# A change to a kernel

A Trainium2 kernel in raw Bass. Each change is traced through the code before it is run; then its result is given, and at the end why.

## The inputs

From the reference program:

~~~python
kernel_name = 'mk_decoder_postln_d1_seqx_r2_33f22c'
~~~

The reference program's inputs, by name, type and shape:

~~~text
x: float32 [8, 100, 512]
ctx_1024: float32 [8, 722, 512]
L0_attn_key: float32 [1024, 4, 512]
L0_attn_value: float32 [1024, 4, 512]
L0_attn_u_w: float32 [1024, 512]
L0_attn_u_b: float32 [1024]
L0_attn_v_w: float32 [1024, 512]
L0_attn_v_b: float32 [1024]
L0_attn_o_w: float32 [512, 1024]
L0_attn_o_b: float32 [512]
L0_attn_pos: float32 [8, 1023]
L0_attn_zero: float32 [8, 1]
L0_attn_neg: float32 [8, 1023]
L0_xattn_Wq: float32 [512, 512]
L0_xattn_bq: float32 [512]
L0_xattn_Wk: float32 [512, 512]
L0_xattn_bk: float32 [512]
L0_xattn_Wv: float32 [512, 512]
L0_xattn_bv: float32 [512]
L0_xattn_Wo: float32 [512, 512]
L0_xattn_bo: float32 [512]
L0_ffn_W1: float32 [8, 2048, 512]
L0_ffn_W2: float32 [8, 512, 2048]
L0_ffn_Wr: float32 [8, 512]
~~~

## The kernel

This version passes the check below. Parts that the changes do not touch are left out, as marked.

~~~python
from collections import namedtuple
import numpy as np
import concourse.bass as bass
from concourse import mybir
F32 = mybir.dt.float32
F32R = mybir.dt.float32r
I32 = mybir.dt.int32
ALU = mybir.AluOpType
ACT = mybir.ActivationFunctionType
AX = mybir.AxisListType.X
P = 128
N, L, D = 8, 100, 512
T = N * L
HT = T // 2
KD = D // P
TILES = -(-T // P)
FULL = T // P
LAST = T - FULL * P
F1 = 2 * D
MH = F1 // P
BS = P // N
AH, AD = 16, 32
HB = AH * L // 2
G4 = AH // 4
E, DFF = 8, 2048
CAPS = (240, 240, 240, 240, 240, 184, 152, 128)
# ... lines 27 to 33 stand in the diff
POS1 = MAX_OVER + 1
STEPS_OVER = -(-(T - min(CAPS)) // CE)
LATE_ROW = [(POS1 + 1) * CE + sum(CAPS[s] for s in LATE[:n]) for n in range(len(LATE))]
ROW_F = LATE_ROW[FINAL]
ROW_L = LATE_ROW[FINAL - 1]
CL = CAPS[LATE[FINAL - 1]]
# ... lines 40 to 46 stand in the diff
EPS = 1e-5
TIE = 1e-37
FIRST_RANKED = TILES - 2
WO_FROM = 3
# ... lines 51 to 54 left out
WARM_ROWS = 12
WARM_FILL = 8
WARM_DRAIN = 4
# ... lines 58 to 66 stand in the diff
FIRST = 12
ORDER = [(1, 0), (1, 1), (2, 0), (1, 2), (2, 1), (1, 3), (2, 2), (2, 3)]
PER = len(ORDER)
EXTRA = 2
FIRST_LOOP = FIRST + PER - 1
TURN = [(1, 0), (2, 3), (1, 1), (2, 0), (1, 2), (2, 1), (1, 3), (2, 2)]
LATE_PIECES = len(LATE) * PER + 1
assert FIRST % RING == 0 and PER % RING == 0
Late = namedtuple("Late", "n")
def rows(t):
    return min(P, T - t * P)
def decoder_layer(nc, x_tok, x_feat, pieces, ffn_pieces, u_b, v_b, o_b, mix_taps, bq, bk, bv_bo,
                  router_w, out):
    routed = nc.dram_tensor("routed", (ROWS, D), F32, kind="Internal").ap()
    expert_out = nc.dram_tensor("expert_out", (ROW_L + 1, D), F32, kind="Internal").ap()
    late_out = nc.dram_tensor("late_out", (CL + 1, D), F32, kind="Internal").ap()
    top = [-(-nc.sbuf_base // 64) * 64]
    def sb(name, shape, dt=F32, offset=None):
        if offset is None:
            offset = top[0]
            top[0] += -(-int(np.prod(shape[1:])) * 4 // 32) * 32
        return nc.alloc_sbuf_tensor_at(name, list(shape), dt, offset=offset)
    FEAT = KD * T * 4
# ... lines 90 to 92 left out
    region_a = top[0]
    xf_hi = sb("xf_hi", [P, KD, T], F32R)
    xf_lo = sb("xf_lo", [P, KD, T], F32R)
    region_b = top[0]
    gated0_hi = sb("gated0_hi", [P, KD, T], F32R)
    gated0_lo = sb("gated0_lo", [P, KD, T], F32R)
    region_c = top[0]
    u_feat = sb("u_feat", [P, KD, T])
    v_tok = sb("v_tok", [P, TILES, 512])
    x = sb("x", [P, TILES, D])
    gated1_hi = sb("gated1_hi", [P, KD, T], F32R, region_a)
    gated1_lo = sb("gated1_lo", [P, KD, T], F32R, region_a + FEAT)
    k_feat = sb("k_feat", [P, KD, T], F32, region_a)
    q_feat = sb("q_feat", [P, KD, T], F32, region_a + FEAT)
    x2_feat = sb("x2_feat", [P, KD, T], F32, region_a)
    squares = sb("squares", [P, TILES, D], F32, region_b)
    diag = sb("diag", [P, T], F32, region_b + TILES * D * 4)
    probs = sb("probs", [L, 2, AH * L], F32, region_b)
    probs_t = sb("probs_t", [L, 2, 2, HB], F32, region_b + 2 * AH * L * 4)
    x_f = sb("x_f", [P, KD, T], F32, region_c)
    x1_hi = sb("x1_hi", [P, KD, T], F32R, region_c)
    x1_lo = sb("x1_lo", [P, KD, T], F32R, region_c + FEAT)
    att_hi = sb("att_hi", [P, KD, T], F32R, region_c)
    att_lo = sb("att_lo", [P, KD, T], F32R, region_c + FEAT)
    moe_top = [region_a]
    def sb_moe(name, shape, dt=F32):
        o = moe_top[0]
        moe_top[0] += int(np.prod(shape[1:])) * 4
        assert moe_top[0] <= region_c
        return sb(name, shape, dt, o)
    xg = sb_moe("xg", [P, CT, D])
    xg_cat = sb_moe("xg_cat", [P, KD, 2, CMAX], F32R)
# ... lines 125 to 137 stand in the diff
    slot0 = sb("slot0", [P, TILES, CMAX], F32R, region_a + FEAT + 2 * TILES * D * 4)
    assert region_a + FEAT + (2 * D + CMAX) * TILES * 4 <= region_c
    v_bias_at = top[0]
    v_bias = sb("v_bias", [P, F1])
    att_bias = sb("att_bias", [P, 2, D], F32, v_bias_at)
    mix_at = top[0]
    mix = sb("mix", [P, MH, P])
    v_att = sb("v_att", [L, 2, D], F32, mix_at)
    o_bias = sb("o_bias", [P, D])
    ident = sb("ident", [P, P])
# ... lines 148 to 150 left out
    before = sb("before", [P, P])
    scale_row = sb("scale_row", [P, T])
    scale_col = sb("scale_col", [P, TILES])
    causal = sb("causal", [L, L])
    zeros = sb("zeros", [P, D])
# ... lines 156 to 183 left out
    slots = sb("slots", [P, CMAX])
# ... lines 185 to 195 left out
    assert top[0] <= nc.sbuf_usable_end, top[0]
    router_top = [region_c]
    def sb_router(name, shape, dt=F32):
        o = router_top[0]
        router_top[0] += -(-int(np.prod(shape[1:])) * 4 // 32) * 32
        assert router_top[0] <= region_c + 2 * FEAT
        return sb(name, shape, dt, o)
# ... lines 203 to 237 left out
    in1 = sb_router("in1", [P, TILES])
    in2 = sb_router("in2", [P, TILES])
    late1 = sb_router("late1", [P, TILES])
# ... lines 241 to 247 stand in the diff
    bank = nc.alloc_psum_tensor("bank", [P, 8, 512], F32)
    def sem(name):
        return nc.alloc_semaphore(name)
# ... lines 251 to 286 left out
    g1_mm, cross_out, h_sum = early_late("g1_mm"), early_late("cross_out"), early_late("h_sum")
    h_act, h_split_hi, h_split = early_late("h_act"), early_late("h_split_hi"), early_late("h_split")
    g2_mm, y_read, y_out = early_late("g2_mm"), early_late("y_read"), early_late("y_out")
    filled, loop_turned, early_out = sem("filled"), sem("loop_turned"), sem("early_out")
# ... lines 291 to 297 stand in the diff
    mean3, ssq_done, std3, rstd3_done, out_done = (sem(s) for s in
                                                   ("mean3", "ssq_done", "std3", "rstd3_done", "out_done"))
# ... lines 300 to 303 left out
    X_PARTS = [(slice(k, k + 1), slice(0, HT)) for k in range(KD)]
    X_PARTS += [(slice(0, KD), slice(HT, 5 * P)), (slice(0, KD), slice(5 * P, T))]
    V0_PART = [slice(512 * k, 512 * (k + 1)) for k in range(KD)]
# ... lines 307 to 319 left out
    def is_first(g):
        return isinstance(g, int) and g == 0
    def after(g):
        return Late(g.n + 1) if isinstance(g, Late) else g + 1
    def cap(g):
        return CAPS[LATE[g.n]] if isinstance(g, Late) else CE
    def parts(c):
        n = -(-c // P)
        return [(s, s * c // n, c // n) for s in range(n)]
    def held(g, behind=0):
        return isinstance(g, Late) and g.n - behind in HELD
    def rows_bank(g):
        return 0 if held(g, 1) else 6
    def signal(pair, g, shift=0):
        return pair[1] if isinstance(g, Late) and g.n >= shift else pair[0]
    def counted(pair, g, per, k, blocks, shift=0):
        if not isinstance(g, Late):
# ... lines 337 to 339 left out
    def piece_slot(g, j):
        return (FIRST + ORDER.index(TURN[j])) % RING if is_first(g) else (FIRST_LOOP + j) % RING
    def piece_count(early, late, g, j, blocks):
        if is_first(g):
            return early, FIRST + ORDER.index(TURN[j]) + 1
        if not isinstance(g, Late):
            return early, g * PER + (FIRST_LOOP - PER + j + 1)
        v = g.n * PER + j - AHEAD + 1
        return (late, v) if v > 0 else (early, blocks * PER + (FIRST_LOOP - PER + AHEAD + v))
    def piece_loaded(g, j):
        slot = piece_slot(g, j)
        if isinstance(g, Late):
            return w_in_late[slot], 16 * ((g.n * PER + j - AHEAD) // RING + 1)
        return w_in[slot], g * (16 * PER // RING) + 16 * ((FIRST_LOOP - PER + j) // RING + 1)
    def step_behind(g, j, blocks):
        which, q = TURN[(j - 1) % PER]
# ... lines 356 to 362 left out
    def rows_out(n):
        return 16 * sum(len(parts(CAPS[LATE[m - 1]] if m else CE)) for m in range(n + 1))
    bc = lambda ap, shape: ap.broadcast_to(list(shape))
    def apart(c):
        return cross[:].rearrange("p b t c -> p (b t c)")[:, 0:KD * c].rearrange("p (j c) -> p j c", j=KD)
    def features(c):
        return y_sb[:].rearrange("p s d -> p (s d)")[:, 0:KD * c].rearrange("p (j c) -> p j c", j=KD)
    def heads8(a, n, r):
        return a[:, n % 2, r * HB:(r + 1) * HB].rearrange("l (h s) -> l h s", s=L)
    with nc.Block() as block:
        @block.sync
        def _(sp):
# ... lines 375 to 379 left out
            def load_x(c):
                ks, cols = X_PARTS[c]
                sp.dma_start(x_f[:, ks, cols], x_feat[:, ks, cols]).then_inc(xt_in[c], 16)
# ... lines 383 to 387 left out
            sp.dma_start(x[0:LAST, FULL, :], x_tok[FULL * P:T]).then_inc(x_in, 16)
# ... lines 389 to 401 left out
            for r0 in range(0, ROWS, P):
                sp.dma_start(routed[r0:r0 + P], zeros[:]).then_inc(zeroed, 16)
# ... lines 404 to 414 left out
            def source(j, mine, behind):
                which, q = TURN[j]
                expert = behind if (which, q) == (2, 3) else mine
                at = ORDER.index((which, q))
# ... lines 419 to 421 left out
            def load_ahead(g, j, from_):
                slot = piece_slot(g, j)
                sp.wait_ge(*piece_count(w_lo, w_lo_late, g, j - RING, blocks))
                sp.dma_start(raw[slot][:], from_).then_inc((w_in_late if isinstance(g, Late) else w_in)[slot], 16)
            def expert_at(pos):
                at = of_block[0:1, pos:pos + 1] if isinstance(pos, int) else of_block[0:1, bass.ds(pos, 1)]
# ... lines 428 to 430 left out
            sp.dma_start(expert_out[ROW_L:ROW_L + 1], zeros[0:1, :]).then_inc(y_out[0], 16)
            sp.dma_start(late_out[CL:CL + 1], zeros[0:1, :]).then_inc(filled, 16)
            for r0 in range(0, POS1 * CE, P):
                sp.dma_start(expert_out[r0:r0 + P], zeros[:]).then_inc(filled, 16)
# ... lines 435 to 458 left out
            for t in range(TILES):
                if t in ON_POOL:
                    sp.wait_ge(out_ready_pool, ON_POOL.index(t) + 1)
# ... lines 462 to 466 left out
        def _(pool):
            pool.memset(ident[:], 0.0).then_inc(consts, 1)
# ... lines 469 to 487 left out
            pool.affine_select(out=valid[:, :, 0], in_=valid[:, :, 0], compare_op=ALU.is_ge, fill=0.0,
                               base=T - 1, pattern=[[-P, TILES]], channel_multiplier=-1).then_inc(consts, 1)
# ... lines 490 to 495 left out
            for s in range(E):
                pool.memset(sizes[:, 0, :, s:s + 1], float(CAPS[s])).then_inc(consts, 1)
# ... lines 498 to 508 left out
            for r, ts in ((P, slice(0, FULL)), (LAST, slice(FULL, TILES))):
                a = x[0:r, ts, :]
                pool.tensor_tensor(a, a, bc(att_bias[0:r, 1:2, :], a.shape), ALU.add).then_inc(res2, 1)
            for n in range(N):
                for r in range(2):
                    pool.wait_ge(s_max, 2 * n + r + 1)
                    s = heads8(probs, n, r)
                    pool.tensor_tensor(s, s, bc(row_max[:, n % 2, 8 * r:8 * r + 8].unsqueeze(2), [L, 8, L]),
                                       ALU.subtract).then_inc(s_sub, 1)
# ... lines 518 to 523 left out
            for i in (FIRST, FIRST + 1):
                pool.wait_ge(w_hi, i + 1)
                pool.tensor_tensor(wlo[i % RING][:], raw[i % RING][:], whi[i % RING][:].bitcast(F32), ALU.subtract)\
# ... lines 527 to 535 left out
            def gather(g):
                pool.wait_ge(*counted(xgt_mm, g, 2, 0, blocks, 1))
                if isinstance(g, Late) and g.n == 1:
                    pool.sem_inc(loop_turned, 1)
                    pool.wait_ge(loop_turned, 1)
                for s, r0, r in parts(cap(g)):
                    at = LATE_ROW[g.n] if isinstance(g, Late) else position(g, blocks) * CE
                    pool.dma_start(xg[0:r, s, :], routed[bass.ds(at + r0, r)]).then_inc(signal(xg_in, g, 1), 16)
# ... lines 544 to 548 left out
            for n in range(1, len(LATE)):
                gather(Late(n))
            pool.wait_ge(y_out[0], blocks * 32 - 16)
            pool.sem_inc(early_out, 1)
            pool.wait_ge(early_out, 1)
            pool.wait_ge(y_out[1], rows_out(FINAL - 1))
            for i, (t, c) in enumerate(PICKS):
                if i == 2 * TILES:
# ... lines 557 to 563 stand in the diff
                    out=pick_buf[i % NPICK][0:rows(t), :], out_offset=None, in_=late_out if c == 2 else expert_out,
                    in_offset=bass.IndirectOffsetOnAxis(ap=(from1, from2, from_l)[c][0:rows(t), t:t + 1], axis=0))\
                    .then_inc(pick_in[i % NPICK], 16)
# ... lines 567 to 572 left out
        def _(act):
            def split_hi(i):
# ... lines 575 to 577 left out
                act.activation(whi[i % RING][:], raw[i % RING][:], ACT.Copy).then_inc(w_hi, 1)
            def x_hi(c):
                ks, cols = X_PARTS[c]
                act.wait_ge(xt_in[c], 16)
                act.activation(xf_hi[:, ks, cols], x_f[:, ks, cols], ACT.Copy).then_inc(xf_hi_done, 1)
            def v_silu(g, t):
                act.wait_ge(v_biased, TILES * g + (V_ORDER.index(t) if g == 0 else t) + 1)
# ... lines 585 to 590 left out
            def gated_hi(g, j):
                act.wait_ge(y_gated, 4 * g + j + 1)
                act.activation((gated1_hi if g else gated0_hi)[:, j, :], u_feat[:, j, :], ACT.Copy)\
                   .then_inc(y_hi, 1)
            for k in range(KD):
                x_hi(k)
                act.wait_ge(v0_in[k] if k < KD - 1 else w_in[0], 16)
                act.activation(whi[0][:, V0_PART[k]], raw[0][:, V0_PART[k]], ACT.Copy).then_inc(v0_hi if k < KD - 1 else w_hi, 1)
# ... lines 599 to 607 left out
            act.activation(scale_col[:], scale_col[:], ACT.Sqrt, scale=1.0 / D)\
# ... lines 609 to 615 left out
            for hf in range(2):
                act.wait_ge(scale_mm, hf + 1)
                act.activation(scale_row[:, hf * HT:(hf + 1) * HT], bank[:, 3 + hf, 0:HT], ACT.Copy)\
# ... lines 619 to 654 left out
            for i in range(8):
                kq(i)
                if i < TILES:
                    r = rows(i)
                    act.wait_ge(x1t_mm, i + 1)
                    act.activation(x1_hi[:, :, i * P:i * P + r],
                                   bank[:, 4 + i % 2, :].rearrange("p (k c) -> p k c", k=KD)[:, :, 0:r],
                                   ACT.Copy).then_inc(x1t_hi, 1)
# ... lines 663 to 671 left out
            def turned(n, r):
# ... lines 673 to 676 left out
                act.activation(probs_t[:, n % 2, r, :].rearrange("s (j c) -> s j c", j=2),
                               bank[0:L, b:b + 2, 0:G4 * L], ACT.Copy).then_inc(pt_done, 1)
# ... lines 679 to 688 left out
            for n in range(N):
# ... lines 690 to 696 left out
                if WO_FROM <= n < WO_FROM + 4:
                    cols = slice((n - WO_FROM) * 512, (n - WO_FROM + 1) * 512)
                    act.wait_ge(w_in[WO % RING], 16 * (WO // RING + 1))
                    act.wait_ge(*released(WO - RING))
                    part = act.activation(whi[WO % RING][:, cols], raw[WO % RING][:, cols], ACT.Copy)
                    if n == WO_FROM + 3:
                        part.then_inc(w_hi, 1)
            split_hi(FIRST)
            split_hi(FIRST + 1)
            def x2_out_of_psum(t):
                r = rows(t)
                act.wait_ge(x2t_mm, t + 1)
                act.activation(x2_feat[:, :, t * P:t * P + r],
                               bank[:, 4 + t % 2, :].rearrange("p (k c) -> p k c", k=KD)[:, :, 0:r],
                               ACT.Copy).then_inc(x2t_done, 1)
# ... lines 712 to 716 left out
            def x2_high(t):
                act.activation(x2_hi[0:rows(t), t, :], x[0:rows(t), t, :], ACT.Copy).then_inc(x2_hi_done, 1)
# ... lines 719 to 742 left out
            def cross_half(g, q, b):
                p, c = 2 * q + b, cap(g)
                act.wait_ge(*counted(g1_mm, g, 8, p + 1, blocks))
                if p >= 2 or not is_first(g):
                    act.wait_ge(*counted(h_sum, g, 8, p - 1, blocks))
                if held(g, 1) and p == 2:
                    act.wait_ge(y_read[1], g.n + 1)
                act.activation(cross[:, b, :, 0:c], bank[:, 2 * b:2 * b + 2, c:2 * c], ACT.Copy)\
                   .then_inc(signal(cross_out, g), 1)
            def hidden_silu(g, q, b):
                act.wait_ge(*counted(h_sum, g, 8, 2 * q + b + 1, blocks))
                a = hidden[:, q % 2, 2 * b:2 * b + 2, 0:cap(g)]
                act.activation(a, a, ACT.Silu).then_inc(signal(h_act, g), 1)
            def results_behind(g):
                late = isinstance(g, Late)
                n = len(parts(CAPS[LATE[g.n - 1]] if late and g.n else CE))
                read, stored = y_read[late], y_out[late]
                if late and g.n:
                    act.wait_ge(stored, rows_out(g.n - 1))
                else:
                    act.wait_ge(y_out[0], (blocks if late else g) * 32 - 16)
                act.wait_ge(*counted(g2_mm, g, 4, 0, blocks))
                if held(g, 1):
                    c = CAPS[LATE[g.n - 1]]
                    act.wait_ge(*counted(h_sum, g, 8, 2, blocks))
                    act.activation(apart(c), bank[:, 4:4 + KD, c:2 * c], ACT.Copy).then_inc(y_apart, 1)
                    return
                act.activation(y_sb[:, 0:n, :], bank[:, 4:4 + n, :], ACT.Copy).then_inc(read, 1)
                act.wait_ge(read, g.n + 1 if late else g)
                results_out(g)
            def results_turned(g):
                i = HELD.index(g.n - 1) + 1
                act.wait_ge(y_turned, i)
                act.activation(y_sb[:], bank[:, 6:8, :], ACT.Copy).then_inc(y_back, 1)
                act.wait_ge(y_back, i)
                results_out(g)
            def results_out(g):
                late = isinstance(g, Late)
                stored = y_out[late]
                if late:
                    at = LATE_ROW[g.n - 1] if g.n else POS1 * CE
                else:
                    at = (position(g, blocks) - 1) * CE
                to, at = (late_out, 0) if late and g.n == FINAL else (expert_out, at)
                for s, r0, r in parts(CAPS[LATE[g.n - 1]] if late and g.n else CE):
                    act.dma_start(to[bass.ds(at + r0, r)], y_sb[0:r, s, :]).then_inc(stored, 16)
            def stream_hi(i):
                act.wait_ge(w_in[i % RING], 16 * (i // RING + 1))
                act.wait_ge(*released(i - RING))
                act.activation(whi[i % RING][:], raw[i % RING][:], ACT.Copy).then_inc(w_hi, 1)
            def hi_ahead(g, j):
                if is_first(g):
                    stream_hi(FIRST + ORDER.index(TURN[j]) + AHEAD)
                    return
                slot = piece_slot(g, j + AHEAD)
                act.wait_ge(*piece_loaded(g, j + AHEAD))
                act.wait_ge(*step_behind(g, j, blocks))
                act.activation(whi[slot][:], raw[slot][:], ACT.Copy)\
                   .then_inc(w_hi_late if isinstance(g, Late) else w_hi, 1)
            def units(g, q, turn=False):
# ... lines 803 to 805 left out
                if turn:
                    xg_halves(after(g))
                hidden_silu(g, q, 1)
            def short_units(g, q, turn=False):
                c = cap(g)
                cross_half(g, q, 0)
                cross_half(g, q, 1)
                if turn:
                    xg_halves(after(g))
                hidden_silu(g, q, 0)
                hidden_silu(g, q, 1)
                act.wait_ge(*counted(h_act, g, 8, 2 * q + 2, blocks))
# ... lines 818 to 827 stand in the diff
                units(g, 0)
                if not is_first(g):
# ... lines 830 to 832 left out
                units(g, 1)
                if held(g, 1):
# ... lines 835 to 845 stand in the diff
                    hi_ahead(g, 6)
                    hidden_silu(g, 3, 0)
# ... lines 848 to 850 left out
                else:
                    hi_ahead(g, 6)
                    units(g, 3, turn=True)
                hi_ahead(g, 7)
            def short_block(g, final=False):
                hi_ahead(g, 0)
                short_units(g, 0)
# ... lines 858 to 860 left out
                short_units(g, 1)
                hi_ahead(g, 3)
# ... lines 863 to 872 stand in the diff
            block_of(0)
            act.wait_ge(filled, POS1 * CE // P * 16 + 16)
# ... lines 875 to 877 left out
            for n in range(FINAL):
                if n in SHORT:
                    short_block(Late(n))
# ... lines 881 to 900 stand in the diff
                act.activation(pick_buf[t][0:r, :], x[0:r, t, :], ACT.Square, bias=less_mean[0:r, t:t + 1],
                               accum_out=ssq3[0:r, t:t + 1]).then_inc(ssq_done, 1)
                act.wait_ge(ssq_done, t + 1)
                act.activation(std3_col[0:r, t:t + 1], ssq3[0:r, t:t + 1], ACT.Sqrt, scale=1.0 / D,
                               bias=eps_col[0:r, :]).then_inc(std3, 1)
        @block.vector
        def _(dve):
# ... lines 908 to 912 left out
            def f(ap):
                return ap.bitcast(F32)
            def split_lo(i):
                dve.wait_ge(w_hi, i + 1)
                dve.tensor_tensor(wlo[i % RING][:], raw[i % RING][:], f(whi[i % RING][:]), ALU.subtract)\
                   .then_inc(w_lo, 1)
            def x_lo(c):
                ks, cols = X_PARTS[c]
                dve.wait_ge(xf_hi_done, c + 1)
                dve.tensor_tensor(xf_lo[:, ks, cols], x_f[:, ks, cols], f(xf_hi[:, ks, cols]), ALU.subtract)\
# ... lines 923 to 931 left out
            def u_scale(g, n):
                j, hf = n // 2, n % 2
                cols = slice(hf * HT, (hf + 1) * HT)
# ... lines 935 to 937 left out
                dve.tensor_tensor(u_feat[:, j, cols], bank[:, n % 4, 0:HT], scale_row[:, cols], ALU.mult)\
                   .then_inc(u_scaled, 1)
            def gate(g, j):
# ... lines 941 to 944 left out
                for b_, c0 in ((a, 0), (a + 1, 512)):
                    u = u_feat[:, j, c0:min(c0 + 512, T)]
# ... lines 947 to 949 left out
                dve.tensor_tensor(lo[:, j, :], u_feat[:, j, :], f(hi[:, j, :]), ALU.subtract).then_inc(y_lo, 1)
            for k in range(KD):
                x_lo(k)
                dve.wait_ge(*((v0_hi, k + 1) if k < KD - 1 else (w_hi, 1)))
                dve.tensor_tensor(wlo[0][:, V0_PART[k]], raw[0][:, V0_PART[k]], f(whi[0][:, V0_PART[k]]), ALU.subtract)\
# ... lines 955 to 961 left out
            for t in range(TILES):
                r = rows(t)
                ins = dve.tensor_scalar(diag[:, t * P:t * P + r], ident[:, 0:r], scale_col[:, t:t + 1], None, ALU.mult)
# ... lines 965 to 1004 left out
            def norm_apply(t, std_done, done):
# ... lines 1006 to 1008 left out
                dve.tensor_scalar(x[0:r, t, :], x[0:r, t, :], mv[0:r, b, 0:1], rstd[0:r, b:b + 1],
                                  ALU.subtract, ALU.mult).then_inc(done, 1)
# ... lines 1011 to 1030 left out
            for t in range(TILES):
# ... lines 1032 to 1035 left out
                dve.tensor_tensor(x1_lo[:, :, t * P:t * P + r],
                                  bank[:, 4 + t % 2, :].rearrange("p (k c) -> p k c", k=KD)[:, :, 0:r],
                                  f(x1_hi[:, :, t * P:t * P + r]), ALU.subtract).then_inc(x1t_lo, 1)
# ... lines 1039 to 1063 left out
            def attended_lo(n):
                dve.wait_ge(at_hi, n + 1)
                mine = lambda a: a[:].rearrange("p k (l n) -> p k l n", n=N)[:, :, :, n]
                dve.tensor_tensor(mine(att_lo), bank[:, 7, 0:KD * L].rearrange("p (k c) -> p k c", k=KD),
                                  f(mine(att_hi)), ALU.subtract).then_inc(at_lo, 1)
# ... lines 1069 to 1136 left out
            def first_low(b):
                c = CAPS[0]
                dve.wait_ge(xgt_hi[0], b + 1)
                dve.tensor_tensor(xg_cat[:, 2 * b:2 * b + 2, 1, 0:c],
                                  bank[:, 6 + b, 0:2 * c].rearrange("p (k c) -> p k c", k=2),
                                  f(xg_cat[:, 2 * b:2 * b + 2, 0, 0:c]), ALU.subtract).then_inc(xgt_lo[0], 1)
# ... lines 1143 to 1168 left out
            dve.tensor_tensor(t_a[:], logits[:], col(r_col), ALU.subtract).then_inc(lg_shift, 1)
# ... lines 1170 to 1229 left out
            def stream_lo(i):
                dve.wait_ge(w_hi, i + 1)
                dve.tensor_tensor(wlo[i % RING][:], raw[i % RING][:], f(whi[i % RING][:]), ALU.subtract)\
                   .then_inc(w_lo, 1)
            def lo_ahead(g, j):
                if is_first(g):
                    stream_lo(FIRST + ORDER.index(TURN[j]) + AHEAD)
                    return
                slot = piece_slot(g, j + AHEAD)
                dve.wait_ge(*piece_count(w_hi, w_hi_late, g, j + AHEAD, blocks))
                dve.tensor_tensor(wlo[slot][:], raw[slot][:], f(whi[slot][:]), ALU.subtract)\
                   .then_inc(w_lo_late if isinstance(g, Late) else w_lo, 1)
            def xg_halves(g):
                c = cap(g)
                for b in range(2):
                    dve.wait_ge(*counted(xgt_hi, g, 2, b + 1, blocks, 1))
                    dve.tensor_tensor(xg_cat[:, 2 * b:2 * b + 2, 1, 0:c],
                                      bank[:, rows_bank(g) + b, 0:2 * c].rearrange("p (k c) -> p k c", k=2),
                                      f(xg_cat[:, 2 * b:2 * b + 2, 0, 0:c]), ALU.subtract)\
                       .then_inc(signal(xgt_lo, g, 1), 1)
            def hidden_sum(g, q, b):
                c = cap(g)
                dve.wait_ge(*counted(cross_out, g, 8, 2 * q + b + 1, blocks))
                dve.tensor_tensor(hidden[:, q % 2, 2 * b:2 * b + 2, 0:c], bank[:, 2 * b:2 * b + 2, 0:c],
                                  cross[:, b, :, 0:c], ALU.add).then_inc(signal(h_sum, g), 1)
            def hidden_halves(g, q):
# ... lines 1256 to 1261 left out
                dve.tensor_tensor(h_lo[:, half, :, 0:c], hidden[:, half, :, 0:c], f(h_hi[:, half, :, 0:c]),
                                  ALU.subtract).then_inc(signal(h_split, g), 1)
            def units(g, q, turn=False):
                hidden_sum(g, q, 0)
                hidden_sum(g, q, 1)
# ... lines 1267 to 1272 stand in the diff
                    r = rows(t)
                    dve.wait_ge(pick_in[i % NPICK], 16 * (i // NPICK + 1))
                    if c:
                        dve.wait_ge(share_done, i)
                    dve.scalar_tensor_tensor(x[0:r, t, :], pick_buf[i % NPICK][0:r, :],
                                             (gate1, gate2, gate_l)[c][0:r, t:t + 1],
                                             x[0:r, t, :], ALU.mult, ALU.add).then_inc(share_done, 1)
            def where_late():
                for at, late, past in ((at1, late1, past1), (at2, late2, past2)):
                    dve.tensor_scalar(late[:], at[:], float(ROW_L), None, ALU.is_ge)
                    dve.tensor_scalar(past[:], at[:], float(ROW_F), None, ALU.is_lt)
# ... lines 1284 to 1286 left out
                dve.scalar_tensor_tensor(past1[:], at1[:], float(ROW_L + CL), late1[:], ALU.subtract, ALU.mult)
                dve.scalar_tensor_tensor(past2[:], at2[:], float(ROW_L + CL), late2[:], ALU.subtract, ALU.mult)
# ... lines 1289 to 1292 left out
            def final_holders():
                for t in range(TILES):
                    last = dve.tensor_scalar(holders[:, t, :], slots[:, 0:CF], place_f[:, t:t + 1], None, ALU.is_equal)
                last.then_inc(holders_done, 1)
            def block_of(g, extra=None):
                lo_ahead(g, 0)
                units(g, 0)
# ... lines 1300 to 1308 stand in the diff
                if extra:
                    extra()
                lo_ahead(g, 4)
                units(g, 2)
                if held(g):
                    hidden_sum(g, 3, 0)
                    lo_ahead(g, 5)
                    hidden_sum(g, 3, 1)
# ... lines 1317 to 1319 left out
                else:
                    lo_ahead(g, 5)
                    lo_ahead(g, 6)
                    units(g, 3, turn=True)
                lo_ahead(g, 7)
            def short_sums(g, q):
                hidden_sum(g, q, 0)
                hidden_sum(g, q, 1)
            def short_low(g, q):
                half, c = q % 2, cap(g)
                dve.wait_ge(*counted(h_split_hi, g, 4, q + 1, blocks))
                dve.tensor_tensor(h_lo[:, half, :, 0:c], hidden[:, half, :, 0:c], f(h_hi[:, half, :, 0:c]),
                                  ALU.subtract).then_inc(signal(h_split, g), 1)
            def short_block(g):
                lo_ahead(g, 0)
                short_sums(g, 0)
                short_low(g, 0)
                lo_ahead(g, 1)
                short_sums(g, 1)
                lo_ahead(g, 2)
                short_low(g, 1)
                lo_ahead(g, 3)
# ... lines 1342 to 1357 stand in the diff
                lo_ahead(g, 4)
                hidden_sum(g, 2, 0)
                add_shares(0, 1)
                hidden_sum(g, 2, 1)
                add_shares(1, 2)
# ... lines 1363 to 1365 left out
                hidden_sum(g, 3, 0)
                add_shares(2, 3)
                hidden_sum(g, 3, 1)
                xg_halves(after(g))
# ... lines 1370 to 1383 stand in the diff
                short_sums(g, 0)
                add_shares(6, 8)
                short_low(g, 0)
                lo_ahead(g, 1)
                add_shares(8, 10)
                short_sums(g, 1)
                lo_ahead(g, 2)
                short_low(g, 1)
                add_shares(10, 12)
                lo_ahead(g, 3)
                add_shares(12, 14)
                short_sums(g, 2)
                lo_ahead(g, 4)
                short_low(g, 2)
                lo_ahead(g, 5)
                add_shares(14, 16)
# ... lines 1400 to 1416 stand in the diff
            block_of(0, where_final)
            blocks = dve.value_load(n_over_blocks[0:1, 0:1], min_val=0, max_val=MAX_OVER) + 2
            with dve.Fori(1, blocks) as g:
                block_of(g)
            for n in range(FINAL):
                if n in SHORT:
                    short_block(Late(n))
                elif n == FINAL - 1:
                    gathering_block(Late(n))
                else:
                    block_of(Late(n), {0: final_holders, 1: where_late}.get(n))
            final_block(Late(FINAL))
# ... lines 1429 to 1432 left out
            def added_final(t):
                r = rows(t)
                dve.wait_ge(add_mm, t + 1)
                return step(dve.scalar_tensor_tensor(x[0:r, t, :], bank[0:r, OUT_BANK[t], :], gate_f[0:r, t:t + 1],
                                                     x[0:r, t, :], ALU.mult, ALU.add, accum_out=sum3[0:r, t:t + 1]))
            def mean_taken(t, added):
                r = rows(t)
                dve.wait_ge(dve_step, added)
                dve.tensor_scalar(less_mean[0:r, t:t + 1], sum3[0:r, t:t + 1], -1.0 / D, None, ALU.mult).then_inc(mean3, 1)
# ... lines 1442 to 1463 left out
        def _(pe):
# ... lines 1465 to 1467 left out
            def mm3(o, a, b, first, last):
                pe.matmul(o, a[0], b[0], start=first, stop=False)
                pe.matmul(o, a[0], b[1], start=False, stop=False)
                return pe.matmul(o, a[1], b[0], start=False, stop=last)
# ... lines 1472 to 1514 left out
            def keep_warm(b, n):
                for _ in range(n):
                    pe.matmul(bank[:, b, 0:P], ones[:], ones[:], start=True, stop=True)
# ... lines 1518 to 1544 left out
            for n in range(8):
                if n < 3:
                    pe.wait_ge(v_biased, V_ORDER.index(4 + n) + 1)
# ... lines 1548 to 1625 left out
            def scores(n):
                cols = slice(n * L, (n + 1) * L)
                for r in range(2):
                    if n >= 1:
                        pe.wait_ge(s_read, 2 * n + r - 1)
                    for g in range(G4):
                        for j in range(2 * r, 2 * r + 2):
                            part = slice(AD * j, AD * (j + 1))
# ... lines 1634 to 1721 left out
            for t in range(TILES - 3, TILES):
                x2_transpose(t)
                route(t - 1)
                if t == TILES - 2:
                    pe.wait_ge(r2_done, 4)
                    keep_warm(3, WARM_LAST)
            route(TILES - 1)
            pe.wait_ge(r2_done, TILES)
            keep_warm(3, WARM_RANK)
# ... lines 1731 to 1737 left out
            keep_warm(3, WARM_SLOT)
            blocks = None
            def through_w1(g, q):
                j = TURN.index((1, q))
                slot = piece_slot(g, j)
# ... lines 1743 to 1746 left out
                w_h, w_l = wh(slot)
                for ft in range(4):
                    p = 2 * q + ft // 2
                    if ft % 2 == 0 and (p >= 2 or not is_first(g)):
                        pe.wait_ge(*counted(h_sum, g, 8, p - 1, blocks))
# ... lines 1752 to 1766 left out
            def through_w2(g, q, slot, c):
                w = wh(slot)
                for s, r0, r in parts(c):
                    for ft in range(4):
                        mm = mm3(bank[0:r, 4 + s, :], [a[:, q % 2, ft, r0:r0 + r] for a in (h_hi, h_lo)],
                                 [a[:, ft, :] for a in w], q == 0 and ft == 0, q == 3 and ft == 3)
                return mm
            def own_w2(g, q):
                j = TURN.index((2, q))
                pe.wait_ge(*piece_count(w_lo, w_lo_late, g, j, blocks))
                pe.wait_ge(*counted(h_split, g, 4, q + 1, blocks))
                if q == 0 and is_first(g):
# ... lines 1779 to 1789 stand in the diff
                    dj = slice(j * P, (j + 1) * P)
                    def w_low(ft):
                        pe.matmul(o[:, 0:c], w_l[:, ft, dj], h_hi[:, q % 2, ft, 0:c], start=False, stop=False)
                    for ft in range(4):
                        last = ft == 3
                        if last:
                            w_low(ft)
                        mm = pe.matmul(o.rearrange("p (x c) -> p x c", x=2), w_h[:, ft, dj],
# ... lines 1798 to 1822 stand in the diff
                pe.wait_ge(*counted(h_split, g, 4, 0, blocks))
                if held(g, 1):
                    feat_w2(3, piece_slot(g, 1), c).then_inc(g2_mm[1], 1)
                else:
                    through_w2(g, 3, piece_slot(g, 1), c).then_inc(signal(g2_mm, g, 1), 1)
            def results_turned(g):
                c = CAPS[LATE[g.n - 1]]
                pe.wait_ge(y_read[1], g.n + 1)
                for s, r0, r in parts(c):
                    for j in range(KD):
                        mm = pe.transpose(bank[0:r, 6 + s, j * P:(j + 1) * P], features(c)[:, j, r0:r0 + r], ident[:])
# ... lines 1834 to 1847 left out
            def turn_rows(g):
                c = cap(g)
                if isinstance(g, Late):
# ... lines 1851 to 1853 left out
                if held(g, 1):
                    pe.wait_ge(h_sum[1], 8 * g.n - 1)
                for b in range(2):
                    pe.wait_ge(*counted(xgt_lo, g, 2, b - 1, blocks, 1))
                    for k in range(2 * b, 2 * b + 2):
                        for s, r0, r in parts(c):
                            at = (k % 2) * c + r0
# ... lines 1861 to 1873 stand in the diff
                if not is_first(g):
                    last_w2_behind(g)
                through_w1(g, 1)
                if held(g, 1):
# ... lines 1878 to 1894 stand in the diff
            keep_warm(4, WARM_ROWS)
            block_of(0)
            blocks = pe.value_load(n_over_blocks[0:1, 0:1], min_val=0, max_val=MAX_OVER) + 2
            with pe.Fori(1, blocks) as g:
                block_of(g)
            for n in range(len(LATE)):
# ... lines 1901 to 1925 stand in the diff
           L0_ffn_W2, L0_ffn_Wr):
    import concourse.bacc as bacc
# ... lines 1928 to 1933 left out
    xt = x.transpose(1, 0, 2).reshape(T, D)
    u_w, v_w, o_w = np.asarray(L0_attn_u_w), np.asarray(L0_attn_v_w), np.asarray(L0_attn_o_w)
    ctx = np.asarray(ctx_1024)[:, :L].reshape(T, D)
# ... lines 1937 to 1943 left out
    w2 = np.asarray(L0_ffn_W2).reshape(E, D, 4, 4, P).transpose(0, 2, 4, 3, 1).reshape(E, 4, P, 2048)
    ffn = np.stack([(w1 if which == 1 else w2)[:, q] for which, q in ORDER], 1).reshape(E * PER, P, 2048)
# ... lines 1946 to 1949 left out
    def col(b):
        return np.asarray(b).reshape(-1, P).T
# ... lines 1952 to 1961 left out
    out = nc.dram_tensor("out", (T, D), F32, kind="ExternalOutput").ap()
    decoder_layer(nc, *args, out)
    result = run_bass_kernel_spmd(nc, [arrays], core_ids=[0])
    return result.results[0]["out"].reshape(L, N, D).transpose(1, 0, 2)
~~~

## The check

Each version is built for the chip and then run in the instruction-level simulator with its race detector on. The run must end, and the outputs must be finite and agree with the reference within bounds. A version can fail by a data race, a semaphore race, a deadlock, NaN or inf, wrong values, a read of memory that it has not written, or a refusal by the build. The simulator fills memory that was never written with NaN and refuses most reads of bytes that still belong to an earlier tile.

## Change 1, to the kernel above

~~~diff
--- before.py
+++ after.py
@@ -27,7 +27,7 @@
 CMAX = CAPS[0]
 CT = -(-CMAX // P)
 CE = CAPS[1]
-LATE = (2, 5, 3, 7, 4, 6)
+LATE = (2, 5, 3, 6, 4, 7)
 FINAL = len(LATE) - 1
 CF = CAPS[LATE[FINAL]]
 MAX_OVER = 7
@@ -40,7 +40,7 @@
 OFF = [0, POS1 * CE] + [LATE_ROW[LATE.index(s)] for s in range(2, E)]
 assert POS1 * CE % P == 0
 ROWS = -(-(ROW_F + CF) // P) * P
-HF = CF // 2
+assert CF <= P
 AHEAD = 3
 NPICK = 9
 RING = 4
@@ -58,9 +58,9 @@
 WARM_TURNED = 4
 WARM_SPLIT = 3
 SHARE_IN = 2
-HELD = (1,)
+HELD = (1, 3)
 SHORT = (3,)
-OUT_BANK = (4, 5, 6, 7, 0, 1, 2)
+OUT_BANK = (5, 6, 7, 0, 1, 2, 3)
 ON_POOL = (0, 2, 4)
 MASKED = -1e30
 V0, U0, U1, V1, O0, O1, WK, CTX0, CTX1, WQ, WV, WO = range(12)
@@ -125,13 +125,10 @@
     hidden = sb_moe("hidden", [P, 2, 4, CMAX])
     h_cat = sb_moe("h_cat", [P, 2, 2, 4, CMAX], F32R)
     h_hi, h_lo = h_cat[:, 0], h_cat[:, 1]
-    y_feat = sb("y_feat", [P, KD, CF], F32, moe_top[0] - 3 * 2 * 4 * CMAX * 4)
-    y_cross = sb("y_cross", [P, KD, CF], F32, moe_top[0])
-    assert KD * CF <= 4 * CMAX
     cross = sb_moe("cross", [P, 2, 2, CMAX])
     y_sb = sb_moe("y_sb", [P, CT, D])
-    final_hi = sb("final_hi", [P, 2, D], F32R, moe_top[0] - 4 * CT * D)
-    final_lo = sb("final_lo", [P, 2, D], F32R, region_a)
+    final_hi = sb("final_hi", [P, D], F32R, moe_top[0] - 4 * CT * D)
+    final_lo = sb("final_lo", [P, D], F32R, region_a)
     pick_buf = [sb_moe(f"pick{i}", [P, D]) for i in range(4)]
     x2_hi = sb("x2_hi", [P, TILES, D], F32R, region_a + FEAT)
     x2_lo = sb("x2_lo", [P, TILES, D], F32R, region_a + FEAT + TILES * D * 4)
@@ -241,7 +238,7 @@
     late2 = sb_router("late2", [P, TILES])
     past1 = sb_router("past1", [P, TILES])
     past2 = sb_router("past2", [P, TILES])
-    share_t = sb_router("share_t", [P, 2, T], F32R)
+    share_t = sb_router("share_t", [P, T], F32R)
     holders_at = router_top[0]
     pick_buf += [sb_router(f"pick{i}", [P, D]) for i in range(4, NPICK)]
     holders = sb("holders", [P, TILES, CF], F32, holders_at)
@@ -291,7 +288,7 @@
     holders_done, share_mm, share_out_done = sem("holders_done"), sem("share_mm"), sem("share_out_done")
     share_done, final_read, final_split, add_mm = (sem(s) for s in
                                                    ("share_done", "final_read", "final_split", "add_mm"))
-    yt_mm, yt_crossed, yt_done, final_turned = (sem(s) for s in ("yt_mm", "yt_crossed", "yt_done", "final_turned"))
+    final_mm = sem("final_mm")
     pick_in = [sem(f"pick_in{i}") for i in range(NPICK)]
     PICKS = [(t, c) for t in range(TILES) for c in range(2)] + [(t, 2) for t in range(TILES)]
     norm2, y_apart, y_turned, y_back = sem("norm2"), sem("y_apart"), sem("y_turned"), sem("y_back")
@@ -557,7 +554,7 @@
                     pool.wait_ge(y_out[1], rows_out(FINAL))
                     pool.wait_ge(filled, POS1 * CE // P * 16 + 16)
                 if i == 4:
-                    pool.wait_ge(share_mm, 2)
+                    pool.wait_ge(share_mm, 1)
                 if i >= NPICK:
                     pool.wait_ge(share_done, i - NPICK + 1)
                 pool.indirect_dma_start(
@@ -818,10 +815,9 @@
                 act.wait_ge(*counted(g2_mm, g, 4, q - 1, blocks))
                 act.activation(h_hi[:, q % 2, :, 0:c], hidden[:, q % 2, :, 0:c], ACT.Copy)\
                    .then_inc(signal(h_split_hi, g), 1)
-            def share_out(part):
-                act.wait_ge(share_mm, part + 1)
-                k = HF
-                act.activation(share_t[0:k, part, :], bank[0:k, 6:8, :].rearrange("p b c -> p (b c)")[:, 0:T], ACT.Copy)\
+            def share_out():
+                act.wait_ge(share_mm, 1)
+                act.activation(share_t[0:CF, :], bank[0:CF, 6:8, :].rearrange("p b c -> p (b c)")[:, 0:T], ACT.Copy)\
                    .then_inc(share_out_done, 1)
             def block_of(g, share=False):
                 hi_ahead(g, 0)
@@ -835,11 +831,9 @@
                     results_turned(g)
                 hi_ahead(g, 3)
                 if share:
-                    share_out(0)
+                    share_out()
                 hi_ahead(g, 4)
                 units(g, 2)
-                if share:
-                    share_out(1)
                 hi_ahead(g, 5)
                 if held(g):
                     cross_half(g, 3, 0)
@@ -863,10 +857,9 @@
                 hi_ahead(g, 4)
                 short_units(g, 2)
                 hi_ahead(g, 5)
+                short_units(g, 3, turn=not final)
                 if not final:
                     hi_ahead(g, 6)
-                short_units(g, 3, turn=not final)
-                if not final:
                     hi_ahead(g, 7)
             xg_halves(0)
             stream_hi(FIRST + 2)
@@ -881,20 +874,10 @@
                 else:
                     block_of(Late(n), n == SHARE_IN)
             short_block(Late(FINAL), final=True)
-            def final_high(j):
-                act.wait_ge(final_turned, j + 1)
-                if j == 0:
-                    act.wait_ge(y_out[1], rows_out(FINAL))
-                b = 2 * (j % 2)
-                act.activation(final_hi[0:HF, :, j * P:(j + 1) * P], bank[0:HF, b:b + 2, 0:P], ACT.Copy).then_inc(final_read, 1)
             act.activation(std3_col[:, 0:1], eps_col[:], ACT.Sqrt)
-            act.wait_ge(h_sum[1], 8 * len(LATE))
-            for j in range(KD):
-                act.wait_ge(yt_mm, j + 1)
-                act.activation(y_cross[:, j, :], bank[:, 4 + j, CF:2 * CF], ACT.Copy).then_inc(yt_crossed, 1)
-                if j:
-                    final_high(j - 1)
-            final_high(KD - 1)
+            act.wait_ge(y_out[1], rows_out(FINAL))
+            act.wait_ge(final_mm, 1)
+            act.activation(final_hi[0:CF, :], bank[0:CF, 4, :], ACT.Copy).then_inc(final_read, 1)
             for t in range(TILES):
                 r = rows(t)
                 act.wait_ge(mean3, t + 1)
@@ -1267,6 +1250,10 @@
                 if turn:
                     xg_halves(after(g))
                 hidden_halves(g, q)
+            def results_summed(g):
+                c = CAPS[LATE[g.n - 1]]
+                dve.wait_ge(y_apart, HELD.index(g.n - 1) + 1)
+                dve.tensor_tensor(features(c), bank[:, 4:4 + KD, 0:c], apart(c), ALU.add).then_inc(y_read[1], 1)
             def add_shares(i0, i1):
                 for i in range(i0, i1):
                     t, c = PICKS[i]
@@ -1300,9 +1287,7 @@
                 if not is_first(g):
                     lo_ahead(g, 1)
                 if held(g, 1):
-                    c = CAPS[LATE[g.n - 1]]
-                    dve.wait_ge(y_apart, HELD.index(g.n - 1) + 1)
-                    dve.tensor_tensor(features(c), bank[:, 4:4 + KD, 0:c], apart(c), ALU.add).then_inc(y_read[1], 1)
+                    results_summed(g)
                 lo_ahead(g, 2)
                 units(g, 1)
                 lo_ahead(g, 3)
@@ -1342,16 +1327,19 @@
                 short_sums(g, 2)
                 lo_ahead(g, 4)
                 short_low(g, 2)
+                hidden_sum(g, 3, 0)
                 lo_ahead(g, 5)
-                short_sums(g, 3)
+                hidden_sum(g, 3, 1)
                 xg_halves(after(g))
+                short_low(g, 3)
                 lo_ahead(g, 6)
-                short_low(g, 3)
                 lo_ahead(g, 7)
             def gathering_block(g):
                 lo_ahead(g, 0)
                 units(g, 0)
                 lo_ahead(g, 1)
+                if held(g, 1):
+                    results_summed(g)
                 lo_ahead(g, 2)
                 units(g, 1)
                 lo_ahead(g, 3)
@@ -1370,14 +1358,6 @@
                 hidden_halves(g, 3)
                 lo_ahead(g, 7)
                 add_shares(3, 5)
-            def feat_sum(j):
-                dve.wait_ge(yt_crossed, j + 1)
-                dve.tensor_tensor(y_feat[:, j, :], bank[:, 4 + j, 0:CF], y_cross[:, j, :], ALU.add).then_inc(yt_done, 1)
-            def final_low(j):
-                b = 2 * (j % 2)
-                dve.wait_ge(final_read, j + 1)
-                dve.tensor_tensor(final_lo[0:HF, :, j * P:(j + 1) * P], bank[0:HF, b:b + 2, 0:P],
-                                  f(final_hi[0:HF, :, j * P:(j + 1) * P]), ALU.subtract).then_inc(final_split, 1)
             def final_block(g):
                 lo_ahead(g, 0)
                 add_shares(5, 6)
@@ -1400,17 +1380,11 @@
                 short_sums(g, 3)
                 add_shares(16, 17)
                 short_low(g, 3)
-                add_shares(17, 19)
-                feat_sum(0)
-                add_shares(19, 20)
-                feat_sum(1)
-                final_low(0)
-                feat_sum(2)
-                final_low(1)
+                add_shares(17, 20)
+                dve.wait_ge(final_read, 1)
+                dve.tensor_tensor(final_lo[0:CF, :], bank[0:CF, 4, :], f(final_hi[0:CF, :]), ALU.subtract)\
+                   .then_inc(final_split, 1)
                 add_shares(20, 21)
-                feat_sum(3)
-                final_low(2)
-                final_low(3)
             first_low(1)
             dve.wait_ge(w_lo, FIRST + 2)
             stream_lo(FIRST + 2)
@@ -1779,11 +1753,11 @@
                     pe.wait_ge(rows_ready, 1)
                 elif q == 0:
                     pe.wait_ge(y_read[isinstance(g, Late)], g.n + 1 if isinstance(g, Late) else g)
-                if isinstance(g, Late) and g.n in HELD + (FINAL,):
+                if held(g):
                     feat_w2(q, piece_slot(g, j), cap(g)).then_inc(g2_mm[1], 1)
                 else:
                     through_w2(g, q, piece_slot(g, j), cap(g)).then_inc(signal(g2_mm, g), 1)
-            def feat_w2(q, slot, c, final=False):
+            def feat_w2(q, slot, c):
                 w_h, w_l = wh(slot)
                 for j in range(KD):
                     o = bank[:, 4 + j, 0:2 * c]
@@ -1798,25 +1772,7 @@
                                        h_cat[:, :, q % 2, ft, 0:c], start=(q == 0 and ft == 0), stop=(q == 3 and last))
                         if not last:
                             w_low(ft)
-                    if final:
-                        mm.then_inc(yt_mm, 1)
-                        if j:
-                            feat_turned(j - 1)
-                if final:
-                    feat_turned(KD - 1)
                 return mm
-            def feat_turned(j):
-                b = 2 * (j % 2)
-                if j == 0:
-                    pe.wait_ge(h_sum[1], 8 * len(LATE))
-                if j >= 2:
-                    pe.wait_ge(final_split, j - 1)
-                if j == KD - 1:
-                    keep_warm(4, WARM_TURNED)
-                pe.wait_ge(yt_done, j + 1)
-                for s, r0, r in parts(CF):
-                    mm = pe.transpose(bank[0:r, b + s, 0:P], y_feat[:, j, r0:r0 + r], ident[:])
-                mm.then_inc(final_turned, 1)
             def last_w2_behind(g):
                 c = CAPS[LATE[g.n - 1]] if isinstance(g, Late) and g.n else CE
                 pe.wait_ge(*piece_count(w_lo, w_lo_late, g, 1, blocks))
@@ -1861,13 +1817,11 @@
                             mm = pe.transpose(bank[:, rows_bank(g) + b, at:at + r], xg[0:r, s, k * P:(k + 1) * P],
                                               ident[0:r, 0:r])
                     mm.then_inc(signal(xgt_mm, g, 1), 1)
-            def share_turned(part):
+            def share_turned():
                 pe.wait_ge(holders_done, 1)
-                k = HF
                 for t in range(TILES):
                     r, at = rows(t), t % 4 * P
-                    mm = pe.transpose(bank[0:k, 6 + t // 4, at:at + r], holders[0:r, t, part * k:part * k + k],
-                                      ident[0:r, 0:r])
+                    mm = pe.transpose(bank[0:CF, 6 + t // 4, at:at + r], holders[0:r, t, :], ident[0:r, 0:r])
                 mm.then_inc(share_mm, 1)
             def block_of(g, share=False, final=False):
                 through_w1(g, 0)
@@ -1878,17 +1832,14 @@
                     results_turned(g)
                 own_w2(g, 0)
                 if share:
-                    pe.wait_ge(y_back, len(HELD))
-                    share_turned(0)
+                    pe.wait_ge(y_back, 1)
+                    share_turned()
                 through_w1(g, 2)
                 own_w2(g, 1)
-                if share:
-                    pe.wait_ge(share_out_done, 1)
-                    share_turned(1)
                 through_w1(g, 3)
                 if not final:
                     if share:
-                        pe.wait_ge(share_out_done, 2)
+                        pe.wait_ge(share_out_done, 1)
                     turn_rows(after(g))
                 own_w2(g, 2)
             select_block0()
@@ -1901,25 +1852,20 @@
                 block_of(Late(n), n == SHARE_IN, n == FINAL)
             pe.wait_ge(w_lo_late, LATE_PIECES - AHEAD)
             pe.wait_ge(h_split[1], 4 * len(LATE))
-            feat_w2(3, piece_slot(Late(FINAL), PER), CF, final=True)
-            def add_final(t, a, s, first, last):
-                r = rows(t)
-                k = HF
-                return pe.matmul(bank[0:r, OUT_BANK[t], :], share_t[0:k, s, t * P:t * P + r], a[0:k, s, :],
-                                 start=first, stop=last)
-            pe.wait_ge(yt_done, KD)
-            keep_warm(7, WARM_SPLIT)
-            pe.wait_ge(final_read, KD)
-            for t in range(2):
-                add_final(t, final_hi, 0, True, False)
-                add_final(t, final_hi, 1, False, False)
-            pe.wait_ge(final_split, KD)
+            through_w2(Late(FINAL), 3, piece_slot(Late(FINAL), PER), CF).then_inc(final_mm, 1)
+            def add_final(t, a, first):
+                r = rows(t)
+                return pe.matmul(bank[0:r, OUT_BANK[t], :], share_t[0:CF, t * P:t * P + r], a[0:CF, :],
+                                 start=first, stop=not first)
+            keep_warm(3, WARM_SPLIT)
+            pe.wait_ge(final_read, 1)
+            for t in range(3):
+                add_final(t, final_hi, True)
+            pe.wait_ge(final_split, 1)
             for t in range(TILES):
-                if t >= 2:
-                    add_final(t, final_hi, 0, True, False)
-                    add_final(t, final_hi, 1, False, False)
-                add_final(t, final_lo, 0, False, False)
-                add_final(t, final_lo, 1, False, True).then_inc(add_mm, 1)
+                if t >= 3:
+                    add_final(t, final_hi, True)
+                add_final(t, final_lo, False).then_inc(add_mm, 1)
 def kernel(x, ctx_1024, L0_attn_key, L0_attn_value, L0_attn_u_w, L0_attn_u_b, L0_attn_v_w, L0_attn_v_b,
            L0_attn_o_w, L0_attn_o_b, L0_attn_pos, L0_attn_zero, L0_attn_neg, L0_xattn_Wq, L0_xattn_bq,
            L0_xattn_Wk, L0_xattn_bk, L0_xattn_Wv, L0_xattn_bv, L0_xattn_Wo, L0_xattn_bo, L0_ffn_W1,
~~~

### Trace

1. Hunks in order.
- `LATE` becomes (2,5,3,6,4,7): late caps 240,184,240,152,240,128; `CF`=128, `CL`=240.
- `HF` removed; `assert CF <= P`.
- `HELD=(1,3)`; `OUT_BANK=(5,6,7,0,1,2,3)`.
- `y_feat`, `y_cross` removed; `final_hi`, `final_lo` become [P,D]; `share_t` becomes [P,T].
- `final_mm` replaces four semaphores.
- Pool: `share_mm` wait 1.
- ACT: one `share_out`; `short_block` moves `hi_ahead(6)` behind `short_units(3)`; the final copy reads bank 4.
- DVE: `results_summed` factored out and called in `gathering_block`; `short_block` reordered; `final_lo` from bank 4.
- PE: `feat_w2` only for held blocks; `feat_turned` removed; one `share_turned`; the final W2 through `through_w2`; `add_final` with K=128.

2. Shapes and space. `assert CF <= P`: 128 holds. `parts(128)`=[(0,0,128)], `parts(152)`=2×76. `apart(152)` takes 608 of 960 columns; `features(152)` 608 of 1024. `feat_w2` output is 304 columns, under 512. `holders` needs 7×128×4=3584 bytes and covers pick4 and most of pick5. SBUF shrinks. `expert_out` stores: n=1..4 end at `LATE_ROW[4]`=`ROW_L`; n=5 stores 240 rows to `late_out`. In bounds.

3. Share counts. `share_mm` and `share_out_done` each rise once, in Late(2). Waits: pool 1, ACT 1, PE 1. Pick 4 overwrites `holders` after `share_mm`≥1, that is after all seven transposes. `pe.wait_ge(y_back, 1)`: ACT's `results_turned(Late(2))` gives 1, as `len(HELD)` did before. `share_t[0:128, 0:800]` is written whole: bank 7 receives columns 0..287 (tiles 4, 5, and 32 of tile 6).

4. Late(3) is now short and held (184→ no: its cap is `CAPS[6]`=152). PE `block_of(Late(3))` order: w1(0), `last_w2_behind`, w1(1), `own_w2(0)`, w1(2), `own_w2(1)`, w1(3), `turn_rows(Late(4))`, `own_w2(2)`. `own_w2(0)` waits `y_read[1]`≥4: increments are Late0 ACT (1), Late1 ACT (2), Late2 DVE `results_summed` (3), Late3 ACT (4), Late4 DVE (5, new call), Late5 ACT (6). Counts match `g.n + 1` throughout. `g2_mm[1]` rises once in either branch.

5. `rows_bank(Late(4))`=0, so `turn_rows` writes banks 0,1 after `h_sum[1]`≥8·4−1=31, the sum (3,0) of Late(3), last reader of banks 0,1. Can 31 be reached? ACT: `hi_ahead(5)`, `cross_half(3,0)`, `cross_half(3,1)`, `xg_halves`. `hi_ahead(g,5)` waits `step_behind(5)`, step TURN[4]=(1,2), which precedes on PE. `hi_ahead(g,6)` waits on TURN[5]=(2,1), `hi_ahead(g,7)` on (1,3); both now follow. DVE: `hidden_sum(3,0)` needs only `cross_out`; `lo_ahead(5)` needs `hi_ahead(5)`, already issued. PE w1(3) needs piece 6, from `lo_ahead(3)`, earlier. `own_w2(2)` needs piece 7 from `lo_ahead(4)`. Late(4) w1(0) needs `lo_ahead(5)`; its behind W2 needs `lo_ahead(6)` and `short_low(3)`, which needs ACT's `h_hi` copy; that waits `g2_mm` for q−1=2, met by `own_w2(1)`. No cycle appears. The loads at 435–458 and most of the `step_behind` body are left out.

6. Late(4), `held(g,1)` true. PE w1(0) rewrites banks 0,1, which hold the turned rows; it must wait `xgt_lo`, in lines 1743–1746, left out. ACT `results_behind` waits `y_out[1]`≥`rows_out(3)`=128, `g2_mm`, `h_sum` count 2 of Late(4), then writes `apart` in `cross` from banks 4–7 and increments `y_apart` to 2. DVE: `units(g,0)`, `lo_ahead(1)`, `results_summed` waits `y_apart`≥2. The next `cross` write: `cross_half` p=2 waits `y_read[1]`≥5. PE `results_turned` waits 5, transposes into banks 6,7; ACT waits `y_turned`≥2, copies `bank[:, 6:8, :]`, `y_back`=2.

7. That copy reads all 128 partitions while only 76 are freshly written. Earlier writes cover the rest: `share_turned` and `turn_rows` write [128] partitions, and `through_w2`/`feat_w2` too; `feat_w2` holds 0:304. Columns 304..511 on partitions 76+: earlier attention and `share_turned` filled bank 6 wholly; bank 7's upper columns depend on left-out lines. Only rows 0:76 are stored.

8. Next writer of banks 6,7: `turn_rows(Late(5))`, `rows_bank`=6. In Late(2) this was ordered by `y_back` wait in the share branch; Late(4) has no share. Is ACT's `results_turned` copy ordered before it? ACT runs `results_turned` after `units(g,1)`, before `units(g,2)`. PE w1(3) waits `h_sum` p−1 with p=6: count 5, which is sum (2,0), needing `cross_half(2,0)`, issued on ACT after `act.wait_ge(y_back, i)`. The chain y_back → cross_out → h_sum → PE closes it. `own_w2(Late4,0)` writes banks 4,5 after `y_read`≥5, past both readers of 4–7.

9. Is bank 6/7 free for `feat_w2` in Late(3)? Rows of Late(3) were turned into banks 6,7 in Late(2); DVE's `xg_halves` read them before `units`/`short_sums` of Late(3), and `own_w2(0)` waits `h_split`, whose DVE instruction is later in a FIFO queue and itself waits. Also w1(0) needs `xgt_lo` for its data. Closed.

10. Final block. `own_w2(Late5,0)` waits `y_read[1]`≥6, then accumulates bank 4 via `through_w2`, `start` at q=0, ft=0; q=3 ends with `final_mm`. ACT waits `y_out[1]`≥`rows_out(5)`=192 (six stores of two parts) before `final_hi` overwrites `y_sb`. DVE reads bank 4 after `final_read`, so after ACT's read. `final_lo` aliases `xg`, last read by `turn_rows(Late5)`, ordered through `final_mm`. `add_shares(17,20)` needs picks gated on `rows_out(FINAL)`, independent of `final_read`.

11. `keep_warm(3, WARM_SPLIT)` writes bank 3 with no wait beside it. Last reader: `hidden_sum(3,1)`. PE earlier waits `h_split[1]`≥24, from `short_low(3)`, which waits `h_split_hi`, after `h_act` count 8, after `h_sum` count 8. Ordered. `add_final` t=0..2 write banks 5,6,7: bank 5 last read by ACT's `results_behind(Late5)` (`y_read` 6); 6,7 by `xg_halves(Late5)`. Banks 0–3 for t=3..6 are free by the same `h_split` chain. Each bank holds one group, `start` on the hi matmul. Bank 4 stays untouched while DVE reads it. PE reads `share_t` after its own `share_out_done` wait.

12. Values. `OFF` follows `LATE.index`; `holders` compares with `slots[:, 0:128]`; the expert per late block comes from left-out lines. y = hi+lo selected by one-hot `share_t`, as before.

13. Forecast. No printed line shows a fault. The riskiest new access is `turn_rows(Late(5))` into banks 6,7 after ACT's copy, closed by `act.wait_ge(y_back, i)` through `h_sum`. The remaining exposure lies in left-out lines of the held path. A pass is expected.

Verdict before the run: it passes the check (chance of passing: 66 in 100).

### Result

The version passed the check.

## Why change 1 passed

A near version failed with a data race:

~~~text
PsumBankConflict: PSUM bank conflict (core 0): DVE READ(bank) and the earlier Activation READ(bank) both use PSUM bank 4, partitions 0-31, and nothing orders them: the earlier instruction is Activation instruction #414 and engine DVE is only synchronized with Activation instructions through #413.
Prior Instruction I-2360 : ACT Activation wait:S[final_mm]>=1 out=[dt.float32r@final_hi_88_set+256:[[512, 128], [1, 256]]] in=[dt.float32@bank_set+2304:[[4096, 128], [1, 256]], 0, 1, 0] func=ActivationFunctionType.Copy  update:S[final_read]++1
[cut]
~~~

From that version to this one:

~~~diff
--- before.py
+++ after.py
@@ -875,12 +875,8 @@
                     block_of(Late(n), n == SHARE_IN)
             short_block(Late(FINAL), final=True)
-            def final_high(j):
-                cols = slice(j * D // 2, (j + 1) * D // 2)
-                act.wait_ge(final_mm, 1)
-                act.activation(final_hi[0:CF, cols], bank[0:CF, 4, cols], ACT.Copy).then_inc(final_read, 1)
             act.activation(std3_col[:, 0:1], eps_col[:], ACT.Sqrt)
             act.wait_ge(y_out[1], rows_out(FINAL))
-            final_high(0)
-            final_high(1)
+            act.wait_ge(final_mm, 1)
+            act.activation(final_hi[0:CF, :], bank[0:CF, 4, :], ACT.Copy).then_inc(final_read, 1)
             for t in range(TILES):
                 r = rows(t)
@@ -1363,9 +1359,4 @@
                 lo_ahead(g, 7)
                 add_shares(3, 5)
-            def final_low(j):
-                cols = slice(j * D // 2, (j + 1) * D // 2)
-                dve.wait_ge(final_read, j + 1)
-                dve.tensor_tensor(final_lo[0:CF, cols], bank[0:CF, 4, cols], f(final_hi[0:CF, cols]), ALU.subtract)\
-                   .then_inc(final_split, 1)
             def final_block(g):
                 lo_ahead(g, 0)
@@ -1391,6 +1382,7 @@
                 short_low(g, 3)
                 add_shares(17, 20)
-                final_low(0)
-                final_low(1)
+                dve.wait_ge(final_read, 1)
+                dve.tensor_tensor(final_lo[0:CF, :], bank[0:CF, 4, :], f(final_hi[0:CF, :]), ALU.subtract)\
+                   .then_inc(final_split, 1)
                 add_shares(20, 21)
             first_low(1)
@@ -1867,10 +1859,10 @@
                                  start=first, stop=not first)
             keep_warm(3, WARM_SPLIT)
-            pe.wait_ge(final_read, 2)
-            for t in range(2):
+            pe.wait_ge(final_read, 1)
+            for t in range(3):
                 add_final(t, final_hi, True)
-            pe.wait_ge(final_split, 2)
+            pe.wait_ge(final_split, 1)
             for t in range(TILES):
-                if t >= 2:
+                if t >= 3:
                     add_final(t, final_hi, True)
                 add_final(t, final_lo, False).then_inc(add_mm, 1)
~~~

The weakest place is the final split. ACT and DVE both read PSUM bank 4 after `through_w2(Late(FINAL), 3, ...)`. It holds because ACT reads the whole bank in one `act.activation(final_hi[0:CF, :], bank[0:CF, 4, :], ACT.Copy).then_inc(final_read, 1)`. DVE's single subtract stands behind `dve.wait_ge(final_read, 1)`, so no ACT read of bank 4 remains when DVE starts.

The near version split both reads into halves of 256 columns. `final_low(0)` waited only for `final_read` ≥ 1, which `final_high(0)` gives, while `final_high(1)` could still be reading columns 256 to 511. The message fits. I-2360 reads `bank_set+2304` (4×512+256) into `final_hi` at +256, and it is Activation #414, while DVE is synchronized only through #413. The DVE line is cut, but the printed waits name it: `final_low(1)` waits for `final_read` ≥ 2, which I-2360 itself gives, so the unordered DVE read of bank 4 is `final_low(0)`.

The rule comes from the message and from the Trainium skill, "PSUM — Partial Sum Buffer": two engines may not use one bank and quadrant at once. This includes two reads at disjoint columns, and colliding readers mostly get wrong data. The kernel before the change also split per `j`, but `b = 2 * (j % 2)` put neighbouring pieces in different banks. Behaviour of these versions on a chip: not run.

The trace in hindsight. Step 10 decided it: "DVE reads bank 4 after `final_read`, so after ACT's read". Step 13 ranked `turn_rows(Late(5))` riskiest; the near run points to bank 4.

Step 7 is false for `through_w2` in "and `through_w2`/`feat_w2` too"; `feat_w2` does write banks 6 and 7 on all 128 partitions. `through_w2` writes `bank[0:r, 4 + s, :]`, that is banks 4 and 5 only, so it covers nothing in banks 6 and 7.

Steps 5 (loads, `step_behind`, `counted`), 6 and 9 (the `xgt_lo` wait), 7 (upper columns of bank 7) and 12 (expert per block) rested on left-out lines. The simulator pass settles those doubts for the check only.

To carry over. When ACT and DVE both read one PSUM bank for a hi/lo split, check that DVE's wait covers every ACT read of that bank and quadrant that nothing orders behind DVE's read, not only its own columns. Column halves of one bank still collide.
